# A change to a kernel

A Trainium2 kernel in raw Bass. Each change is traced through the code before it is run; then its result is given, and at the end why.

## The inputs

The reference program's inputs, by name, type and shape:

~~~text
L0_attn_x: float32 [2, 1024, 128]
L0_attn_time_decay: float32 [128]
L0_attn_time_first: float32 [128]
L0_attn_w_tk: float32 [128, 128]
L0_attn_w_tv: float32 [128, 128]
L0_attn_w_tr: float32 [128, 128]
L0_attn_w_ck: float32 [128, 512]
L0_attn_w_cv: float32 [512, 128]
L0_attn_w_cr: float32 [128, 128]
L0_attn_ln1_g: float32 [128]
L0_attn_ln1_b: float32 [128]
L0_attn_ln2_g: float32 [128]
L0_attn_ln2_b: float32 [128]
L0_attn_mix_k: float32 [1, 1, 128]
L0_attn_mix_v: float32 [1, 1, 128]
L0_attn_mix_r: float32 [1, 1, 128]
L0_attn_cmix_k: float32 [1, 1, 128]
L0_attn_cmix_r: float32 [1, 1, 128]
L0_ffn_gw1: float32 [32, 128]
L0_ffn_gb1: float32 [32]
L0_ffn_gw2: float32 [8, 32]
L0_ffn_gb2: float32 [8]
L0_ffn_qWm: float32 [128, 128]
L0_ffn_qU: float32 [8, 128, 16]
L0_ffn_qS: float32 [8, 16]
L0_ffn_qV: float32 [8, 16, 128]
L0_ffn_qb: float32 [128]
L0_ffn_kWm: float32 [128, 128]
L0_ffn_kU: float32 [8, 128, 16]
L0_ffn_kS: float32 [8, 16]
L0_ffn_kV: float32 [8, 16, 128]
L0_ffn_kb: float32 [128]
L0_ffn_vWm: float32 [128, 128]
L0_ffn_vU: float32 [8, 128, 16]
L0_ffn_vS: float32 [8, 16]
L0_ffn_vV: float32 [8, 16, 128]
L0_ffn_vb: float32 [128]
L0_ffn_oWm: float32 [128, 128]
L0_ffn_oU: float32 [8, 128, 16]
L0_ffn_oS: float32 [8, 16]
L0_ffn_oV: float32 [8, 16, 128]
L0_ffn_ob: float32 [128]
~~~

## The kernel

This version passes the check below. Parts that the changes do not touch are left out, as marked.

~~~python
import concourse.bass as bass
from concourse import mybir
from contextlib import ExitStack
B, T, C = 2, 1024, 128
P = 128
TILES = B * T // P
CHUNK = 512
CHUNKS = B * T // CHUNK
HEADS, HD = 16, 8
EXPERTS, RANK, GATE_H = 8, 16, 32
PAIRS = B * HEADS // 2
KEY_TILES = T // P
PARTS = 3
HALF = 64
MAX_ROW = 32
LEAD = 17
UNITS = 16
LEAD_UNITS = 8
TURN_PLACE = 4
SPLIT_STEP = 4
A_PLACES = 33
PV_BANK, A_BANK = 4, 5
WEFF_AT = ((5, 0), (6, 0), (7, 0), (7, 1))
CHUNK_ORDER = (0, 2, 1, 3)
MIX_SLOTS = 8
K_PARTS = (3, 3, 2)
SETS = 4
QUARTERS, QT = 4, 256
PRODUCT_STEP = {"mean": 17, "var": 18, "cr": 22, "ck0": 23, "ck1": 25, "ck2": 26, "ck3": 27, "cv": 29}
EPS = 1e-5
NEG_INF = -1e38
SCALE = float(HD) ** -0.5
COLS = ["ln1_g", "ln1_b", "ln2_g", "ln2_b", "mix_k", "mix_v", "mix_r", "cmix_k", "cmix_r",
        "decay", "first", "qb", "kb", "qS", "kS", "vS", "oS"]
MATS = ["qW", "kW", "vW", "oW", "qV", "kV", "vV", "oV", "qU", "kU", "vU", "oU",
        "tk", "tv", "tr", "cr", "ck0", "ck1", "ck2", "ck3", "cv0", "cv1", "cv2", "cv3"]
MOE = 12
def build(nc, x, cols, mats, rows, gw1, gb1, gw2, gb2, out):
    F32, BF16 = mybir.dt.float32, mybir.dt.bfloat16
    ALU, ACT, AX = mybir.AluOpType, mybir.ActivationFunctionType, mybir.AxisListType
    ctx = ExitStack()
    with ctx:
        def sb(name, shape, dt=F32):
            return ctx.enter_context(nc.sbuf_tensor(name, shape, dt))
        def sem(name):
            return ctx.enter_context(nc.semaphore(name))
# ... lines 47 to 60 left out
        RT = sb("RT", [P, B, T])
# ... lines 62 to 89 left out
        work = sb("work", [P, 2, CHUNKS, CHUNK])
        parts = sb("parts", [P, 2, PARTS, CHUNKS, CHUNK], BF16)
        ctx_T, den_T = (parts[:, t, 0:2, :, :].rearrange("p i n t -> p (i n t)").bitcast(F32).rearrange(
            "p (n t) -> p n t", t=CHUNK) for t in range(2))
        V = sb("V", [P, PAIRS, KEY_TILES, 2 * HD])
        q_main = sb("q_main", [P, SETS, T], BF16)
        k_main = sb("k_main", [P, SETS, T], BF16)
        q_tail = sb("q_tail", [P, 2, T], BF16)
        k_tail = sb("k_tail", [P, 2, T], BF16)
        quarter_in = sb("quarter_in", [P, CHUNKS, CHUNK])
        v_op = sb("v_op", [P, 2, KEY_TILES, 2, 32])
        probs = sb("probs", [P, 4, 2, CHUNK])
        neg_half = sb("neg_half", [P, 2, KEY_TILES * 2 * 2])
        neg_max = sb("neg_max", [P, 2, KEY_TILES * 2])
        max_rows = sb("max_rows", [2 * KEY_TILES, 2, P])
        max_res = sb("max_res", [2 * KEY_TILES, 2, P])
        zero_rows = sb("zero_rows", [2 * KEY_TILES, P])
        max_parts = sb("max_parts", [2 * KEY_TILES, 2, PARTS, P], BF16)
        ctx_sb = sb("ctx_sb", [P, 2, CHUNK])
        ctx_dram = nc.dram_tensor("ctx_dram", [PAIRS, P, CHUNK], F32).ap()
        banks = ctx.enter_context(nc.psum_tensor("banks", [P, 8, CHUNK], F32))
        def col(name):
            i = COLS.index(name)
            return col_sb[:, i:i + 1]
        def mat(name):
            return mat_sb[:, MATS.index(name), :]
        centred2 = sem("centred2")
        log_var_q = sem("log_var_q")
        cr_step = sem("cr_step")
        gated = sem("gated")
        relu_ready = sem("relu_ready")
        a_read = sem("a_read")
        max_parts_ready = sem("max_parts_ready")
        ctx_copied = sem("ctx_copied")
        moe_in = sem("moe_in")
        rest_in = sem("rest_in")
        cleared = sem("cleared")
        ones_set = sem("ones_set")
        v_ready = sem("v_ready")
        v_set = sem("v_set")
        b_ready = sem("b_ready")
        pv_done = sem("pv_done")
        final_ready = sem("final_ready")
        out_done = sem("out_done")
        consts = sem("consts")
        mean_w_ok = sem("mean_w_ok")
        ident_ok = sem("ident_ok")
        lower_ok = sem("lower_ok")
        zeros_ok = sem("zeros_ok")
        eps_ok = sem("eps_ok")
        run_set = sem("run_set")
        rt_ready = sem("rt_ready")
        keys_cleared = sem("keys_cleared")
        xn_ready = sem("xn_ready")
# ... lines 144 to 205 left out
        a_ready = sem("a_ready")
# ... lines 207 to 251 left out
        x1, sq2, xc2, rs2 = w1, d1, d2, d3
        kk = [lo_u, hi_u, lo_y, hi_y]
        ecr, gx = gate_q, rec
        run = sb("run", [P, 4, B, QT + 1])
        run_max, run_sum, run_acc, h2 = (run[:, i, :, :] for i in range(4))
        def bank(i):
            return banks[:, i, :]
        def columns_of(t, n):
            return t[:, n // 2, CHUNK * (n % 2):CHUNK * (n % 2 + 1)]
        def token_tiles(t):
            return t.rearrange("c (p k) -> c k p", k=CHUNK // P)
        def part_bank(j, b):
            return j // 2, 2 * b + j % 2
        fill_order = ["h0", "h1", "h2", "h3", "v0", "v1"] + [f"kvr{m}" for m in range(6)] + ["v2", "v3"]
        fill_order += [f"kvr{m}" for m in range(6, 12)]
        def fill_bank(name):
            return (4 + fill_order.index(name)) % 5
        def h_bank(u):
            return fill_bank(f"h{u}")
        def v_bank(n):
            return fill_bank(f"v{n}")
        def kvr_bank(m):
            return fill_bank(f"kvr{m}")
        def flat(t):
            return t[:, :, :].rearrange("p b t -> p (b t)")
        def places(first, last):
            return [divmod(n, A_PLACES) for n in range(first, last)]
        def unit_places(unit):
            at = 2 * unit + (2 * unit >= TURN_PLACE)
            return at, at + 1
        def place_of(k):
            u = k if k < TURN_PLACE else k - 1
            return u % 2, u // 4, u // 2 % 2
        def exists(it, pair, k):
            n = it * SETS + pair
            if not isinstance(n, int):
                return True
            return 1 <= n <= PAIRS if k == TURN_PLACE else n < PAIRS
        def a_count(it, pair, k):
            n = it * SETS + pair
            if isinstance(n, int) and n == 0:
                return k if k < TURN_PLACE else k - 1
            if isinstance(n, int) and n == PAIRS:
                return PAIRS * A_PLACES - 1
            return n * A_PLACES + k - 1
        turns, place_turns = [], []
        for t in range(SETS * KEY_TILES):
            here = []
            for half in range(2):
                ahead, unit = divmod(LEAD_UNITS + 2 * (t % KEY_TILES) + half, UNITS)
                pair = t // KEY_TILES + 1 + ahead
                here.append([(pair, k) for k in unit_places(unit)])
                if unit == TURN_PLACE // 2 - 1:
                    here[-1].append((pair, TURN_PLACE))
            place_turns.append((range(len(turns), len(turns) + len(here[0])),
                                range(len(turns) + len(here[0]), len(turns) + len(here[0]) + len(here[1]))))
            turns += here[0] + here[1]
            turns += [name for name, step in PRODUCT_STEP.items() if step == t]
        assert turns[0] == divmod(A_PLACES + LEAD, A_PLACES)
        assert (len(turns) + 1) % 3 == 0
        def product_bank(name):
            return turn_bank(turns.index(name))
        def turn_bank(turn):
            return bank(A_BANK + (turn + A_PLACES + LEAD - 1) % 3)
        taken_by = {"mean": (centred2, 1, 1), "var": (log_var_q, 1, 1), "cr": (cr_step, 2, 1),
                    "cv": (gated, 1, 1)}
        for i in range(4):
            taken_by[f"ck{i}"] = (relu_ready, 4, i + 1)
        def wait_for_bank(pe, it, turn):
            if turn < 3:
                pe.wait_ge(a_read, a_count(it, *turns[turn]) - 1)
                return
            turn -= 3
            while isinstance(turns[turn], tuple) and not exists(it, *turns[turn]):
                turn -= 3
            if isinstance(turns[turn], tuple):
                pe.wait_ge(a_read, a_count(it, *turns[turn]) + 1)
            else:
                taken, of, n = taken_by[turns[turn]]
                pe.wait_ge(taken, it * of + n)
        def program(eng, head, rest, tail):
            head(0, 0, 0)
            for p in range(PAIRS):
                rest(p, p % SETS, p // SETS)
                if p + 1 < PAIRS:
                    head(p + 1, (p + 1) % SETS, (p + 1) // SETS)
            tail()
        def first(p):
            return isinstance(p, int) and p == 0
        block = ctx.enter_context(nc.Block())
        @block.sync
        def _(sp):
            def head_parts(p, e, t):
                head, b = (2 * p + e) % HEADS, 2 * p // HEADS
                return parts[HD * head:HD * head + HD, t, :, 2 * b:2 * b + 2, :].rearrange("d i n t -> d i (n t)")
            def load_pair(p, s, heads=(0, 1)):
                for e in heads:
                    for i, used in enumerate(K_PARTS):
                        here = slice(HALF * e + PARTS * HD * i, HALF * e + PARTS * HD * i + used * HD)
                        sp.dma_start(q_main[here, s, :], head_parts(p, e, 0)[:, i:i + 1, :].to_broadcast([HD, used, T])
                                     ).then_inc(main_in[s][e], 16)
                        sp.dma_start(k_main[here, s, :], head_parts(p, e, 1)[:, 0:used, :]
                                     ).then_inc(main_in[s][e], 16)
            def load_tails(p, s):
                for e in range(2):
                    last = slice(HALF * e, HALF * e + HD)
                    sp.dma_start(q_tail[last, s, :], head_parts(p, e, 0)[:, 2, :]).then_inc(tail_in[s], 16)
                    sp.dma_start(k_tail[last, s, :], head_parts(p, e, 1)[:, 2, :]).then_inc(tail_in[s], 16)
            def place_max(p, s):
                sp.wait_ge(max_parts_ready, p + 1)
                for i in range(PARTS):
                    for e in range(2):
                        sp.dma_start(q_tail[HALF * e + MAX_ROW + i:HALF * e + MAX_ROW + i + 1, s % 2, :],
                                     max_parts[KEY_TILES * e:KEY_TILES * (e + 1), s % 2, i, :]
                                     ).then_inc(max_in[s % 2], 16)
            def stage_v(p, s):
                sp.dma_start(v_op[:, s % 2, :, :, :].rearrange("p k e w -> p (k e) w")[:, :, 0:HD],
                             V[:, bass.ds(p, 1), :, :].rearrange("p o k (e d) -> p (o k e) d", e=2)
                             ).then_inc(v_in[s % 2], 16)
            def store_ctx(p, s):
                sp.wait_ge(ctx_copied, p + 2)
                sp.dma_start(ctx_dram[bass.ds(p, 1), :, :].rearrange("o r t -> (o r) t"), ctx_sb[:, s % 2, :]
                             ).then_inc(ctx_out[s % 2], 16)
# ... lines 375 to 382 left out
            for j in range(CHUNKS):
                sp.wait_ge(part_ready[j], PARTS)
            load_pair(0, 0)
            load_tails(0, 0)
# ... lines 387 to 392 left out
            for j in range(CHUNKS):
                sp.wait_ge(part_ready[j], 2 * PARTS)
            sp.wait_ge(v_ready, CHUNKS)
            def head(p, j, it):
                if not first(p):
                    store_ctx(p - 1, (j - 1) % SETS)
            def rest(p, j, it):
                if not isinstance(p, int) or p + 3 < PAIRS:
                    sp.wait_ge(b_ready, p * 16 + 1)
                    load_pair(p + 3, (j + 3) % SETS, heads=(0,))
                if not isinstance(p, int) or p + 1 < PAIRS:
                    sp.wait_ge(pv_done, p * 8 + 1)
                    stage_v(p + 1, (j + 1) % SETS)
                    load_tails(p + 1, (p + 1) % 2)
                    place_max(p + 1, (j + 1) % SETS)
                if not isinstance(p, int) or p + 3 < PAIRS:
                    load_pair(p + 3, (j + 3) % SETS, heads=(1,))
            def load_contexts(b):
                for s in range(2):
                    sp.wait_ge(ctx_out[s], 16 * (PAIRS // 4) * (b + 1) + 1)
                for hs in range(2):
                    at = (b * (HEADS // 2) * 4 + hs) * 32 * CHUNK
                    head_step = 2 * 32 * CHUNK
                    sp.dma_start(den_T[:, 2 * b + hs, :], bass.AP(
                        ctx_dram.tensor, at + HD * CHUNK, [[head_step, HEADS], [0, HD], [1, CHUNK]])
                    ).then_inc(attn_in[2 * b + hs], 16)
                    sp.dma_start(ctx_T[:, 2 * b + hs, :], bass.AP(
                        ctx_dram.tensor, at, [[head_step, HEADS], [CHUNK, HD], [1, CHUNK]])
                    ).then_inc(attn_in[2 * b + hs], 16)
            def tail():
                load_contexts(0)
                store_ctx(PAIRS - 1, SETS - 1)
                load_contexts(1)
                ov = out.rearrange("b (n p k) c -> (b n) p k c", p=P, k=CHUNK // P)
                for n in range(CHUNKS):
                    sp.wait_ge(final_ready, n + 1)
                    sp.dma_start(ov[n], x_sb[:, 4 * n:4 * n + 4, :]).then_inc(out_done, 16)
                sp.wait_ge(out_done, 16 * CHUNKS)
            program(sp, head, rest, tail)
        @block.gpsimd
        def _(pool):
# ... lines 434 to 452 left out
            g.memset(run[:, 1, :, QT:QT + 1], 1.0)
            g.memset(run[:, 2:4, :, QT:QT + 1], 0.0).then_inc(run_set, 1)
            pool.nop().then_inc(rt_ready, 1)
            for s in range(2):
                g.memset(ctx_sb[:, s, 0:1], 0.0).then_inc(ctx_out[s], 1)
# ... lines 458 to 480 left out
            def shifted(n, by):
                at = 1 + CHUNK * (n % 2) - by
                return hT[:, n // 2, at:at + CHUNK]
            pool.wait_ge(x_transposed, CHUNKS)
            for u, n in enumerate(CHUNK_ORDER):
                pool.wait_ge(h_ready, max(u + 1, CHUNK_ORDER.index(n - n % 2) + 1))
                g.tensor_tensor(h_shift[n], shifted(n, 0), shifted(n, 1), ALU.subtract).then_inc(h_diff, 1)
                for m in range(3 * u, 3 * u + 3):
                    pool.wait_ge(h_scaled, m + 1)
                    g.tensor_tensor(mix_slot[m % MIX_SLOTS], mix_slot[m % MIX_SLOTS], shifted(n, 1), ALU.add
                                    ).then_inc(h_mixed, 1)
            pool.wait_ge(rows_in, 16)
            for n in range(CHUNKS):
                here = V[:, 8 * (n // 2):8 * (n // 2) + 8, 4 * (n % 2):4 * (n % 2) + 4, :]
                pool.wait_ge(v_read, n + 1)
                for k in range(CHUNK // P):
                    tc = 4 * (n % 2) + k
                    here = V[:, 8 * (n // 2):8 * (n // 2) + 8, tc, :]
                    last = g.tensor_tensor(here, here, vb_ob[:, 0:1, :].rearrange("p o (r w) -> p (o r) w", w=2 * HD),
                                           ALU.add)
                last.then_inc(v_ready, 1)
            pool.wait_ge(run_set, 1)
            def split_max(p, s, it=0, pair=0):
                rows_, res_ = max_rows[:, s % 2, :], max_res[:, s % 2, :]
                m0, m1, m2 = (max_parts[:, s % 2, i, :] for i in range(PARTS))
                transposed = a_count(it, pair + 1, TURN_PLACE) + 1
                pool.wait_ge(a_read, transposed)
                if not (isinstance(p, int) and p < 2):
                    pool.wait_ge(b_ready, (p - 1) * 16 + 1)
                g.tensor_tensor(m0, rows_, zero_rows[:, :], ALU.add).then_inc(max_part, 1)
                pool.wait_ge(max_part, p * 3 + 1)
                g.tensor_tensor(res_, rows_, m0, ALU.subtract).then_inc(max_part, 1)
                pool.wait_ge(max_part, p * 3 + 2)
                g.tensor_tensor(m1, res_, zero_rows[:, :], ALU.add).then_inc(max_part, 1)
                pool.wait_ge(max_part, p * 3 + 3)
                g.tensor_tensor(m2, res_, m1, ALU.subtract).then_inc(max_parts_ready, 1)
            def less_previous(cur, prev):
                g.tensor_tensor(dh[:, :, :], cur, prev, ALU.subtract).then_inc(shift_diff, 1)
            def mix(q, i, prev):
                pool.wait_ge(scaled_diff, q * 2 + i + 1)
                g.tensor_tensor(mix_in[i][:, :, :], mix_in[i][:, :, :], prev, ALU.add).then_inc(mixed, 1)
            def branch(t, q):
                if t == 1:
                    pool.wait_ge(rt_ready, q + 1)
                    ends = run[:, :, :, :].rearrange("p i b t -> p (i b) t")
                    g.tensor_tensor(ends[:, :, 0], ends[:, :, QT], zero_c[:, 0:1].to_broadcast([P, 4 * B]),
                                    ALU.add).then_inc(carried, 1)
                    for window, whole in ((k_q, k_of), (gate_q, gate_of), (v_q, v_of), (x_q, xnT[:, :, :])):
                        g.tensor_copy(window[:, :, :], whole[:, :, bass.ds(q * QT, QT)]).then_inc(windows, 1)
                if t == 3:
                    pool.wait_ge(run_max_ready, q * 2 + 2)
                    before, after = run_max[:, :, 0:QT], run_max[:, :, 1:]
                    for d, above, below in ((d1, before, after), (d2, k_q[:, :, :], after),
                                            (d3, before, k_q[:, :, :])):
                        g.tensor_tensor(d[:, :, :], above, below, ALU.subtract).then_inc(exponents, 1)
                if t == 9:
                    pool.wait_ge(exponents, q * 3 + 3)
                    pool.wait_ge(log_sum, q + 1)
                    g.tensor_tensor(d3[:, :, :], d3[:, :, :], ln_s[:, :, :], ALU.add).then_inc(pp_less_k, 1)
                if t == 11:
                    pool.wait_ge(weights_ready, q * 4 + 2)
                    pool.wait_ge(windows, q * 4 + 4)
                    g.tensor_tensor(ev[:, :, :], hi_u[:, :, :], v_q[:, :, :], ALU.mult).then_inc(ev_ready, 1)
                if t == 13:
                    pool.wait_ge(weights_ready, q * 4 + 4)
                    g.tensor_tensor(den[:, :, :], lo_y[:, :, :], hi_y[:, :, :], ALU.add).then_inc(den_ready, 1)
                    g.tensor_tensor(num[:, :, :], hi_y[:, :, :], v_q[:, :, :], ALU.mult).then_inc(y_terms, 1)
                if t == 14:
                    pool.wait_ge(log_den, q + 1)
                    g.tensor_tensor(den[:, :, :], den[:, :, :], gate_q[:, :, :], ALU.add).then_inc(log_both, 1)
                    pool.wait_ge(acc_ready, q * 2 + 2)
                    g.tensor_tensor(ev[:, :, :], lo_y[:, :, :], run_acc[:, :, 0:QT], ALU.mult).then_inc(y_terms, 1)
                    pool.wait_ge(y_terms, q * 2 + 2)
                    g.tensor_tensor(num[:, :, :], num[:, :, :], ev[:, :, :], ALU.add).then_inc(num_ready, 1)
                if t == 16:
                    pool.wait_ge(num_ready, q + 1)
                    pool.wait_ge(rec_ready, q + 1)
                    g.tensor_tensor(num[:, :, :], num[:, :, :], rec[:, :, :], ALU.mult).then_inc(ry_ready, 1)
                    pool.wait_ge(ry_ready, q + 1)
                    g.tensor_tensor(x1[:, :, :], num[:, :, :], x_q[:, :, :], ALU.add).then_inc(x1_ready, 1)
                if t == 17:
                    pool.wait_ge(centred2, q + 1)
                    g.tensor_tensor(sq2[:, :, :], xc2[:, :, :], xc2[:, :, :], ALU.mult).then_inc(squared2, 1)
                if t == 18:
                    pool.wait_ge(rs2_ready, q + 1)
                    g.tensor_tensor(h2[:, :, 1:], xc2[:, :, :], rs2[:, :, :], ALU.mult).then_inc(h2_hat, 1)
                if t == 19:
                    pool.wait_ge(h2_ready, q + 1)
                    pool.wait_ge(carried, q + 1)
                    less_previous(h2[:, :, 1:], h2[:, :, 0:QT])
                if t == 21:
                    for i in range(2):
                        mix(q, i, h2[:, :, 0:QT])
                if t == 30:
                    here = x_sb[:, 4 * q:4 * q + 4, :]
                    g.tensor_tensor(here, here, vb_ob[:, 1:2, :].to_broadcast([P, 4, C]), ALU.add
                                    ).then_inc(xob_ready, 1)
                for i in range(4):
                    if t != PRODUCT_STEP[f"ck{i}"]:
                        continue
                    pool.wait_ge(relu_ready, q * 4 + i + 1)
                    g.tensor_tensor(kk[i][:, :, :], kk[i][:, :, :], kk[i][:, :, :], ALU.mult).then_inc(kk_ready, 1)
            split_max(0, 0)
            pool.wait_ge(kvr_read, 3 * CHUNKS)
            pool.wait_ge(gate_ready, CHUNKS)
            def head(p, j, it):
                branch(j * KEY_TILES, it)
            def rest(p, j, it):
                for step in range(1, KEY_TILES):
                    branch(j * KEY_TILES + step, it)
                    if step == SPLIT_STEP and (not isinstance(p, int) or p + 1 < PAIRS):
                        split_max(p + 1, (j + 1) % SETS, it, j + 1)
            program(pool, head, rest, lambda: None)
        @block.scalar
        def _(act):
# ... lines 596 to 621 left out
            def keep_xnT(n):
                act.wait_ge(x_transposed, n + 1)
                a.copy(columns_of(xnT, n), bank(n)).then_inc(xnT_ready, 1)
            act.wait_ge(gate_h_ps, 1)
            act.wait_ge(small_in, 64)
# ... lines 627 to 638 left out
            act.wait_ge(moe_in, 16)
            a.activation(mat("qW"), mat("qW"), ACT.Copy, scale=SCALE).then_inc(q_scaled, 1)
            act.wait_ge(qb_ready, 2)
            def part(j, b, i):
                t, n = part_bank(j, b)
                act.wait_ge(left_ps[j], PARTS * b + i + 1)
                a.activation(parts[:, t, i, n, :], bank(j), ACT.Identity,
                             bias=col("kb") if t else qb_s[:, 0:1]).then_inc(part_ready[j], 1)
            for i in range(PARTS):
                for j in (0, 2):
                    part(j, 0, i)
            for u, n in enumerate(CHUNK_ORDER):
                act.wait_ge(h_transposed, u + 1)
                a.activation(hT[:, n // 2, 1 + CHUNK * (n % 2):1 + CHUNK * (n % 2 + 1)], bank(h_bank(u)), ACT.Identity,
                             bias=col("ln1_b"), scale=col("ln1_g")).then_inc(h_ready, 1)
            def keep_v(n):
                act.wait_ge(v_ps, n + 1)
                here = V[:, 8 * (n // 2):8 * (n // 2) + 8, 4 * (n % 2):4 * (n % 2) + 4, :]
                a.copy(here.rearrange("p r k w -> p k r w"), bank(v_bank(n)).rearrange(
                    "p (k r w) -> p k r w", k=CHUNK // P, w=2 * HD)).then_inc(v_read, 1)
            def scale_shift(u):
                act.wait_ge(h_diff, u + 1)
                for m in range(3 * u, 3 * u + 3):
                    if m >= MIX_SLOTS:
                        act.wait_ge(kvr_ps, m - MIX_SLOTS + 1)
                    a.activation(mix_slot[m % MIX_SLOTS], h_shift[CHUNK_ORDER[u]], ACT.Copy,
                                 scale=col("mix_" + "kvr"[m % 3])).then_inc(h_scaled, 1)
            def keep_kvr(u):
                n = CHUNK_ORDER[u]
                kept = ((k_all, ACT.Copy, 1.0), (v_all, ACT.Copy, 1.0), (gate_all, ACT.Exp, -1.0))
                for i, (there, func, scale) in enumerate(kept):
                    act.wait_ge(kvr_ps, 3 * u + i + 1)
                    a.activation(there[n], bank(kvr_bank(3 * u + i)), func, scale=scale).then_inc(kvr_read, 1)
                act.wait_ge(kvr_read, 3 * u + 3)
                a.activation(gate_all[n], gate_all[n], ACT.Ln, bias=1.0).then_inc(gate_ready, 1)
            keep_v(0)
            keep_v(1)
            scale_shift(0)
            scale_shift(1)
            keep_kvr(0)
            scale_shift(2)
            keep_kvr(1)
            scale_shift(3)
            keep_v(2)
            keep_v(3)
            keep_kvr(2)
            keep_kvr(3)
            for i in range(PARTS):
                for j in range(CHUNKS):
                    part(j, 1, i)
            weights = ((lo_u, -1.0, 0.0), (hi_u, 1.0, 0.0), (lo_y, -1.0, col("first")), (hi_y, 1.0, neg_first[:, :]))
            def branch(t, q):
                if t == 5:
                    for i, (d, w) in enumerate(((d1, w1), (d2, w2))):
                        act.wait_ge(exponents, q * 3 + i + 1)
                        a.activation(w[:, :, :], d[:, :, :], ACT.Exp, bias=col("decay")).then_inc(decays_ready, 1)
                if t == 8:
                    act.wait_ge(sum_ready, q * 2 + 2)
                    a.activation(ln_s[:, :, :], run_sum[:, :, 0:QT], ACT.Ln).then_inc(log_sum, 1)
                if 9 <= t < 13:
                    weight, sign, bias = weights[t - 9]
                    act.wait_ge(pp_less_k, q + 1)
                    a.activation(weight[:, :, :], d3[:, :, :], ACT.Relu, scale=sign, bias=bias).then_inc(clipped, 1)
                    act.wait_ge(clipped, q * 4 + t - 8)
                    a.activation(weight[:, :, :], weight[:, :, :], ACT.Exp, scale=-1.0).then_inc(weights_ready, 1)
                if t == 14:
                    act.wait_ge(den_ready, q + 1)
                    a.activation(den[:, :, :], den[:, :, :], ACT.Ln).then_inc(log_den, 1)
                if t == 15:
                    act.wait_ge(log_both, q + 1)
                    a.activation(rec[:, :, :], den[:, :, :], ACT.Exp, scale=-1.0).then_inc(rec_ready, 1)
                if t == PRODUCT_STEP["var"]:
                    act.wait_ge(var2_ps, q + 1)
                    a.activation(flat(rs2), product_bank("var"), ACT.Ln, bias=eps_c[:, 0:1]).then_inc(log_var_q, 1)
                    act.wait_ge(log_var_q, q + 1)
                    a.activation(rs2[:, :, :], rs2[:, :, :], ACT.Exp, scale=-0.5).then_inc(rs2_ready, 1)
                if t == 19:
                    act.wait_ge(h2_hat, q + 1)
                    a.activation(h2[:, :, 1:], h2[:, :, 1:], ACT.Identity, bias=col("ln2_b"), scale=col("ln2_g")
                    ).then_inc(h2_ready, 1)
                if t == 20:
                    act.wait_ge(shift_diff, q + 1)
                    for i, name in enumerate(("cmix_r", "cmix_k")):
                        a.activation(mix_in[i][:, :, :], dh[:, :, :], ACT.Copy, scale=col(name)
                        ).then_inc(scaled_diff, 1)
                for i in range(4):
                    if t == PRODUCT_STEP[f"ck{i}"]:
                        act.wait_ge(ck_ps, q * 4 + i + 1)
                        a.activation(flat(kk[i]), product_bank(f"ck{i}"), ACT.Relu).then_inc(relu_ready, 1)
                if t == PRODUCT_STEP["cr"]:
                    act.wait_ge(cr_ps, q + 1)
                    a.activation(flat(ecr), product_bank("cr"), ACT.Exp, scale=-1.0).then_inc(cr_step, 1)
                if t == 24:
                    act.wait_ge(cr_step, q * 2 + 1)
                    a.activation(ecr[:, :, :], ecr[:, :, :], ACT.Ln, bias=1.0).then_inc(cr_step, 1)
                if t == 28:
                    act.wait_ge(cr_step, q * 2 + 2)
                    a.activation(ecr[:, :, :], ecr[:, :, :], ACT.Exp, scale=-1.0).then_inc(cr_ready, 1)
            def exps(p, step):
                for h in range(2):
                    act.wait_ge(b_ready, p * 16 + 2 * step + h + 1)
                    a.activation(probs[:, (2 * step + h) % 4, :, :], banks[:, 2 * h:2 * h + 2, :],
                                 ACT.Exp).then_inc(b_read, 1)
            def copy_ctx(p, s, before):
                act.wait_ge(pv_done, (p + 1) * 8)
                act.wait_ge(ctx_out[s % 2], before * 16 + 1)
                a.copy(ctx_sb[:, s % 2, :], bank(PV_BANK)).then_inc(ctx_copied, 1)
            def head(p, j, it):
                exps(p, 0)
                if not first(p):
                    copy_ctx(p - 1, (j - 1) % SETS, it * 2 + (j - 1) // 2)
                branch(j * KEY_TILES, it)
            def rest(p, j, it):
                for step in range(1, KEY_TILES):
                    exps(p, step)
                    branch(j * KEY_TILES + step, it)
            def tail():
                copy_ctx(PAIRS - 1, SETS - 1, (PAIRS - 1) // 2)
                for n in range(CHUNKS):
                    act.wait_ge(attn_in[n], 32)
                    a.activation(den_T[:, n, :], den_T[:, n, :], ACT.Ln).then_inc(den_step, 1)
                    act.wait_ge(den_step, 2 * n + 1)
                    a.activation(den_T[:, n, :], den_T[:, n, :], ACT.Exp, scale=-1.0).then_inc(den_step, 1)
            program(act, head, rest, tail)
        @block.vector
        def _(dve):
            v = nc.vector
            v.memset(k_tail[:, :, :], 0.0).then_inc(keys_cleared, 1)
            def normalise(n):
                for i in range(4 * n, 4 * n + 4):
                    v.tensor_scalar(xn_tok[:, i, :], x_sb[:, i, :], moments[:, i, 0:1], rstd[:, i:i + 1],
                                    ALU.subtract, ALU.mult).then_inc(xn_ready, 1)
            def measure(n):
                dve.wait_ge(x_in[n], 16)
                for i in range(4 * n, 4 * n + 4):
                    v.bn_stats(stats[:, i, :], x_sb[:, i, :]).then_inc(stats_ready, 1)
                for i in range(4 * n, 4 * n + 4):
                    dve.wait_ge(stats_ready, i + 1)
                    v.bn_aggr(moments[:, i, :], stats[:, i, :]).then_inc(moments_ready, 1)
# ... lines 778 to 790 left out
            def link(ins):
                ins.then_inc(gate_chain, 1)
                chain[0] += 1
                dve.wait_ge(gate_chain, chain[0])
# ... lines 795 to 823 left out
            def scale_u(i):
                for b in range(B):
                    v.tensor_scalar(u_s[:, i, b, :], mat("qkvo"[i] + "U"), sg[:, i, b:b + 1], None, ALU.mult
                                    ).then_inc(us_ready, 1)
            scale_u(0)
            scale_u(1)
            def add_main(i):
                dve.wait_ge(weff_ps, i + 1)
                at, half = WEFF_AT[i]
                v.tensor_tensor(w_eff[:, i, :, :], bank(at)[:, B * P * half:B * P * (half + 1)].rearrange(
                    "p (b o) -> p b o", b=B), mat("qkvo"[i] + "W").rearrange("p (u o) -> p u o", u=1).to_broadcast(
                    [P, B, P]), ALU.add).then_inc(weff_ready, 1)
            dve.wait_ge(q_scaled, 2)
            add_main(0)
            add_main(1)
            scale_u(2)
            scale_u(3)
            def part(j, b, i):
                t, n = part_bank(j, b)
                dve.wait_ge(left_ps[j], PARTS * b + i + 1)
                v.tensor_scalar(parts[:, t, i, n, :], bank(j), col("kb") if t else qb_s[:, 0:1], None, ALU.add
                                ).then_inc(part_ready[j], 1)
            dve.wait_ge(qb_ready, 2)
            part(1, 0, 0)
            part(3, 0, 0)
            part(1, 0, 1)
            dve.wait_ge(weff_ps, 4)
            add_main(2)
            add_main(3)
            part(3, 0, 1)
            part(1, 0, 2)
            part(3, 0, 2)
            def scan(q, out_, c0, c1, op0, op1, done):
                for b in range(B):
                    data1 = c1.to_broadcast([P, QT]) if c1 is not None and len(c1.shape) == 2 else c1[:, b, :]
                    v.tensor_tensor_scan(out_[:, b, 1:], c0[:, b, :], data1, out_[:, b, 0:1], op0, op1
                    ).then_inc(done, 1)
            def branch(t, q):
                if t == 2:
                    dve.wait_ge(carried, q + 1)
                    dve.wait_ge(windows, q * 4 + 1)
                    scan(q, run_max, k_q, col("decay"), ALU.max, ALU.add, run_max_ready)
                if t == 6:
                    dve.wait_ge(decays_ready, q * 2 + 2)
                    scan(q, run_sum, w1, w2, ALU.mult, ALU.add, sum_ready)
                if t == 12:
                    dve.wait_ge(ev_ready, q + 1)
                    scan(q, run_acc, lo_u, ev, ALU.mult, ALU.add, acc_ready)
                if t == PRODUCT_STEP["mean"]:
                    dve.wait_ge(mean2_ps, q + 1)
                    v.tensor_tensor(flat(xc2), flat(x1), product_bank("mean"), ALU.subtract).then_inc(centred2, 1)
                if t == PRODUCT_STEP["cv"]:
                    dve.wait_ge(cr_ready, q + 1)
                    dve.wait_ge(cv_ps, q + 1)
                    v.tensor_tensor(flat(gx), product_bank("cv"), flat(ecr), ALU.mult).then_inc(gated, 1)
                    dve.wait_ge(gated, q + 1)
                    v.tensor_tensor(RT[:, :, bass.ds(q * QT, QT)], x1[:, :, :], gx[:, :, :], ALU.add
                    ).then_inc(rt_ready, 1)
            def read_place(it, pair, k, src):
                if not exists(it, pair, k):
                    return
                n, s, pair_n = a_count(it, pair, k), pair % 2, it * SETS + pair
                if k == TURN_PLACE:
                    if not isinstance(pair_n, int) or pair_n >= 2:
                        dve.wait_ge(max_parts_ready, pair_n - 1)
                    dve.wait_ge(a_ready, n + 1)
                    v.tensor_copy(max_rows[:, (s + 1) % 2, :], src[0:2 * KEY_TILES, 0:P]).then_inc(a_read, 1)
                    return
                e, c, h = place_of(k)
                u = 16 * e + 2 * c + h
                dve.wait_ge(a_ready, n + 1)
                v.tensor_reduce(neg_half[:, s, u:u + 1], src, axis=AX.X, op=ALU.max, negate=True
                ).then_inc(a_read, 1)
                if k == A_PLACES - 1:
                    dve.wait_ge(a_read, n + 1)
                    v.tensor_reduce(neg_max[:, s, :], neg_half[:, s, :].rearrange("p (c h) -> p c h", h=2),
                                    axis=AX.X, op=ALU.min).then_inc(half_combined, 1)
            for pair, k in places(0, A_PLACES + LEAD):
                read_place(0, pair, k, bank(A_BANK + a_count(0, pair, k) % 3))
            def one_step(t, it):
                for turn in (*place_turns[t][0], *place_turns[t][1]):
                    read_place(it, *turns[turn], turn_bank(turn))
                branch(t, it)
            def head(p, j, it):
                one_step(j * KEY_TILES, it)
            def rest(p, j, it):
                for step in range(1, KEY_TILES):
                    one_step(j * KEY_TILES + step, it)
            def tail():
                dve.wait_ge(xob_ready, CHUNKS)
                for b in range(B):
                    for n in (2 * b, 2 * b + 1):
                        dve.wait_ge(attn_in[n], 32)
                        dve.wait_ge(den_step, 2 * n + 2)
                        v.tensor_tensor(ctx_T[:, n, :], ctx_T[:, n, :], den_T[:, n, :], ALU.mult
                        ).then_inc(attn_ready, 1)
                    for n in (2 * b, 2 * b + 1):
                        dve.wait_ge(final_ps, n + 1)
                        here = x_sb[:, 4 * n:4 * n + 4, :].rearrange("p k c -> p (k c)")
                        v.tensor_tensor(here, here, bank(n), ALU.add).then_inc(final_ready, 1)
            program(dve, head, rest, tail)
        @block.tensor
        def _(pe):
# ... lines 927 to 936 left out
            def turn_x(n):
                for k in range(CHUNK // P):
                    last = nc.tensor.transpose(token_tiles(bank(n))[:, k, :], xn_tok[:, 4 * n + k, :], ident[:, :])
                last.then_inc(x_transposed, 1)
            pe.wait_ge(pooled_ready, 1)
# ... lines 942 to 952 left out
            def expert_weights(i):
                at, half = WEFF_AT[i]
                pe.wait_ge(us_ready, 2 * i + 2)
                mm(bank(at)[:, B * P * half:B * P * (half + 1)], mat("qkvo"[i] + "V"),
                   u_s[:, i, :, :].rearrange("p b o -> p (b o)"), start=True, stop=True).then_inc(weff_ps, 1)
            def project(j, b):
                t, n = part_bank(j, b)
                pe.wait_ge(xnT_ready, CHUNKS if b else j + 1)
                mm(bank(j), w_eff[:, t, b, :], columns_of(xnT, n), start=True, stop=True).then_inc(left_ps[j], 1)
            def take_part(j, b, i):
                t, n = part_bank(j, b)
                pe.wait_ge(part_ready[j], PARTS * b + i + 1)
                mm(bank(j), neg_ident[:, :], parts[:, t, i, n, :], start=False, stop=True,
                   skip_group_check=True).then_inc(left_ps[j], 1)
# ... lines 967 to 986 left out
            def bank_free(name):
                u = fill_order.index(name)
                if fill_bank(name) < 4:
                    pe.wait_ge(part_ready[fill_bank(name)], PARTS)
                if u < 5:
                    return
                read = fill_order[:u - 4]
                for what, done in (("h", h_ready), ("v", v_read), ("kvr", kvr_read)):
                    count = sum(r.rstrip("0123456789") == what for r in read)
                    if count:
                        pe.wait_ge(done, count)
            def turn_h(u):
                n = CHUNK_ORDER[u]
                bank_free(f"h{u}")
                pe.wait_ge(h_tok_ready, u + 1)
                for k in range(CHUNK // P):
                    last = nc.tensor.transpose(token_tiles(bank(h_bank(u)))[:, k, :], h_tok[:, 4 * n + k, :], ident[:, :])
                last.then_inc(h_transposed, 1)
            def values_of(n):
                bank_free(f"v{n}")
                pe.wait_ge(weff_ready, 3)
                for k in range(CHUNK // P):
                    at = CHUNK * (n % 2) + P * k
                    last = mm(bank(v_bank(n))[:, P * k:P * k + P], xnT[:, n // 2, at:at + P], w_eff[:, 2, n // 2, :],
                              start=True, stop=True)
                last.then_inc(v_ps, 1)
            def mix_product(m):
                bank_free(f"kvr{m}")
                pe.wait_ge(rest_in, 16)
                pe.wait_ge(h_mixed, m + 1)
                mm(bank(kvr_bank(m)), mat("t" + "kvr"[m % 3]), mix_slot[m % MIX_SLOTS], start=True, stop=True
                   ).then_inc(kvr_ps, 1)
# ... lines 1019 to 1025 left out
            pe.wait_ge(ones_set, 1)
            def fill_place(it, pair, k, dst):
                s = pair % SETS
                if k == TURN_PLACE:
                    pe.wait_ge(half_combined, it * SETS + pair)
                    nc.tensor.transpose(dst[0:2 * KEY_TILES, 0:P], neg_max[:, (pair + 1) % 2, :],
                                        ident[:, :]).then_inc(a_ready, 1)
                    return
                e, c, h = place_of(k)
                if k < 2:
                    pe.wait_ge(main_in[s][e], (it + pair // SETS + 1) * 96)
                mm(dst, q_main[HALF * e:HALF * (e + 1), s, P * c:P * c + P],
                   k_main[HALF * e:HALF * (e + 1), s, CHUNK * h:CHUNK * h + CHUNK],
                   start=True, stop=True).then_inc(a_ready, 1)
            def between(n):
                if n in (3, 5, 7):
                    mix_product(3 + (n - 3) // 2)
                if n in (9, 11):
                    values_of(2 + (n - 9) // 2)
                if n in (13, 15, 17, 19, 21, 23):
                    mix_product(6 + (n - 13) // 2)
                if n in (25, 27, 29, 31):
                    j = (n - 25) // 2
                    if j == 0:
                        pe.wait_ge(kvr_read, 3 * CHUNKS)
                        pe.wait_ge(v_read, CHUNKS)
                    project(j, 1)
                if 34 <= n < 42:
                    i, j = divmod(n - 34, CHUNKS)
                    take_part(j, 1, i)
            for pair, k in places(0, A_PLACES + LEAD):
                if not exists(0, pair, k):
                    continue
                n = a_count(0, pair, k)
                if n >= 3:
                    pe.wait_ge(a_read, n - 2)
                fill_place(0, pair, k, bank(A_BANK + n % 3))
                between(n)
            for j in range(CHUNKS):
                pe.wait_ge(part_ready[j], 2 * PARTS)
            def fill_turn(it, turn):
                if exists(it, *turns[turn]):
                    wait_for_bank(pe, it, turn)
                    fill_place(it, *turns[turn], turn_bank(turn))
            def product(q, name):
                turn = turns.index(name)
                dst = turn_bank(turn)
                wait_for_bank(pe, q, turn)
                def columns(weights, moving, start=True, stop=True):
                    for g in range(0, P, 32):
                        last = mm(dst[g:g + 32, :], weights[:, g:g + 32], moving, start=start, stop=stop)
                    return last
                if name == "mean":
                    pe.wait_ge(x1_ready, q + 1)
                    columns(mean_w, flat(x1)).then_inc(mean2_ps, 1)
                elif name == "var":
                    pe.wait_ge(squared2, q + 1)
# ... lines 1083 to 1086 left out
                elif name == "cv":
# ... lines 1088 to 1090 left out
                    last.then_inc(cv_ps, 1)
                else:
                    pe.wait_ge(mixed, q * 2 + 2)
                    columns(mat(name), flat(mix_in[1])).then_inc(ck_ps, 1)
            def scores(p, s, step, h):
                if not (first(p) and step == 0):
                    pe.wait_ge(b_read, p * 16 + 2 * step + h - 1)
                for q_rows, k_rows, used in ((q_main, k_main, HALF), (q_tail, k_tail, MAX_ROW + PARTS)):
                    for e in range(2):
                        at = s if q_rows is q_main else s % 2
                        last = mm(bank(2 * h + e), k_rows[HALF * e:HALF * e + used, at, P * step:P * step + P],
                                  q_rows[HALF * e:HALF * e + used, at, CHUNK * h:CHUNK * h + CHUNK],
                                  start=(q_rows is q_main), stop=(q_rows is q_tail))
                last.then_inc(b_ready, 1)
            def values(p, s, step):
                pe.wait_ge(b_read, p * 16 + 2 * step + 2)
                for e in range(2):
                    for h in range(2):
                        g = 32 * (2 * e + h)
                        last = mm(banks[g:g + 32, PV_BANK, :], v_op[:, s % 2, step, e, :],
                                  probs[:, (2 * step + h) % 4, e, :], start=(step == 0), stop=(step == KEY_TILES - 1))
                last.then_inc(pv_done, 1)
            def one_step(p, j, it, step):
                t = j * KEY_TILES + step
                todo = place_turns[t]
                for turn in todo[0]:
                    fill_turn(it, turn)
                if step == 0:
                    pe.wait_ge(tail_in[p % 2], (p // 2 + 1) * 64)
                    pe.wait_ge(max_in[j % 2], (it * 2 + j // 2 + 1) * 32 * PARTS)
                scores(p, j, step, 0)
                scores(p, j, step, 1)
# ... lines 1123 to 1134 left out
            def head(p, j, it):
                one_step(p, j, it, 0)
            def rest(p, j, it):
                for step in range(1, KEY_TILES):
                    one_step(p, j, it, step)
            def tail():
                values(PAIRS - 1, SETS - 1, KEY_TILES - 1)
                pe.wait_ge(b_read, PAIRS * 2 * KEY_TILES)
                pe.wait_ge(rt_ready, QUARTERS + 1)
                for n in range(CHUNKS):
                    for k in range(4):
                        mm(bank(n)[:, P * k:P * k + P], token_tiles(columns_of(RT, n))[:, k, :], ident[:, :],
                           start=(k == 0), stop=False)
                for n in range(CHUNKS):
                    pe.wait_ge(attn_ready, n + 1)
                    for k in range(4):
                        last = mm(bank(n)[:, P * k:P * k + P], token_tiles(ctx_T[:, n, :])[:, k, :],
                                  w_eff[:, 3, n // 2, :], start=False, stop=(k == 3))
                    last.then_inc(final_ps, 1)
            program(pe, head, rest, tail)
def kernel(**inputs):
# ... lines 1156 to 1158 left out
    def arr(name):
        return np.asarray(inputs[name])
# ... lines 1161 to 1185 left out
    args = [nc.dram_tensor(n, v.shape, mybir.dt.from_np(v.dtype), kind="ExternalInput").ap()
            for n, v in arrays.items()]
    out = nc.dram_tensor("out_0_dram", (B, T, C), mybir.dt.float32, kind="ExternalOutput").ap()
# ... lines 1189 to 1192 left out
~~~

## The check

Each version is built for the chip and then run in the instruction-level simulator with its race detector on. The run must end, and the outputs must be finite and agree with the reference within bounds. A version can fail by a data race, a semaphore race, a deadlock, NaN or inf, wrong values, a read of memory that it has not written, or a refusal by the build. The simulator fills memory that was never written with NaN and refuses most reads of bytes that still belong to an earlier tile. The race detector takes semaphore waits and drains, with what follows from them, as order. Queue order serves between TensorE's matmuls and transposes, except in the row-tile case below; on another engine it does not order a compute instruction's write after an earlier compute instruction's read, whatever the distance. It also counts as data races, when nothing orders them, two engines on one PSUM bank and 32-partition quadrant, reads included; two matmuls from different row tiles of one tiling mode into one bank and quadrant; and two Pool instructions in which different Q7 cores both read or both write the same 16 partitions, the cores being counted from each operand's start partition. A wait on an engine's compute instruction covers its earlier compute instructions. Most reads of SBUF or PSUM bytes last written under another tensor's name are refused, padding included.

## Change 1, to the kernel above

~~~diff
--- before.py
+++ after.py
@@ -119,6 +119,7 @@
         gated = sem("gated")
         relu_ready = sem("relu_ready")
         a_read = sem("a_read")
+        turn_read = sem("turn_read")
         max_parts_ready = sem("max_parts_ready")
         ctx_copied = sem("ctx_copied")
         moe_in = sem("moe_in")
@@ -294,6 +295,11 @@
             if isinstance(n, int) and n == PAIRS:
                 return PAIRS * A_PLACES - 1
             return n * A_PLACES + k - 1
+        fill_seq = [(n, k) for n in range(PAIRS + 1) for k in range(A_PLACES) if exists(0, n, k)]
+        def read_of(at):
+            n, k = fill_seq[at]
+            turned = sum(place[1] == TURN_PLACE for place in fill_seq[:at + 1])
+            return (turn_read, turned) if k == TURN_PLACE else (a_read, at + 1 - turned)
         turns, place_turns = [], []
         for t in range(SETS * KEY_TILES):
             here = []
@@ -319,13 +325,13 @@
             taken_by[f"ck{i}"] = (relu_ready, 4, i + 1)
         def wait_for_bank(pe, it, turn):
             if turn < 3:
-                pe.wait_ge(a_read, a_count(it, *turns[turn]) - 1)
+                pe.wait_ge(*read_of(a_count(it, *turns[turn]) - 2))
                 return
             turn -= 3
             while isinstance(turns[turn], tuple) and not exists(it, *turns[turn]):
                 turn -= 3
             if isinstance(turns[turn], tuple):
-                pe.wait_ge(a_read, a_count(it, *turns[turn]) + 1)
+                pe.wait_ge(*read_of(a_count(it, *turns[turn])))
             else:
                 taken, of, n = taken_by[turns[turn]]
                 pe.wait_ge(taken, it * of + n)
@@ -503,8 +509,7 @@
             def split_max(p, s, it=0, pair=0):
                 rows_, res_ = max_rows[:, s % 2, :], max_res[:, s % 2, :]
                 m0, m1, m2 = (max_parts[:, s % 2, i, :] for i in range(PARTS))
-                transposed = a_count(it, pair + 1, TURN_PLACE) + 1
-                pool.wait_ge(a_read, transposed)
+                pool.wait_ge(turn_read, p + 1)
                 if not (isinstance(p, int) and p < 2):
                     pool.wait_ge(b_ready, (p - 1) * 16 + 1)
                 g.tensor_tensor(m0, rows_, zero_rows[:, :], ALU.add).then_inc(max_part, 1)
@@ -572,6 +577,9 @@
                     for i in range(2):
                         mix(q, i, h2[:, :, 0:QT])
                 if t == 30:
+                    pool.wait_ge(gated, q + 1)
+                    g.tensor_tensor(RT[:, :, bass.ds(q * QT, QT)], x1[:, :, :], gx[:, :, :], ALU.add
+                                    ).then_inc(rt_ready, 1)
                     here = x_sb[:, 4 * q:4 * q + 4, :]
                     g.tensor_tensor(here, here, vb_ob[:, 1:2, :].to_broadcast([P, 4, C]), ALU.add
                                     ).then_inc(xob_ready, 1)
@@ -651,6 +659,11 @@
                 act.wait_ge(h_transposed, u + 1)
                 a.activation(hT[:, n // 2, 1 + CHUNK * (n % 2):1 + CHUNK * (n % 2 + 1)], bank(h_bank(u)), ACT.Identity,
                              bias=col("ln1_b"), scale=col("ln1_g")).then_inc(h_ready, 1)
+            def copy_turned(n, src):
+                if n >= 2:
+                    act.wait_ge(max_parts_ready, n - 1)
+                act.wait_ge(a_ready, fill_seq.index((n, TURN_PLACE)) + 1)
+                a.copy(max_rows[:, (n + 1) % 2, :], src[0:2 * KEY_TILES, 0:P]).then_inc(turn_read, 1)
             def keep_v(n):
                 act.wait_ge(v_ps, n + 1)
                 here = V[:, 8 * (n // 2):8 * (n // 2) + 8, 4 * (n % 2):4 * (n % 2) + 4, :]
@@ -683,7 +696,10 @@
             keep_v(3)
             keep_kvr(2)
             keep_kvr(3)
-            for i in range(PARTS):
+            for j in range(CHUNKS):
+                part(j, 1, 0)
+            copy_turned(1, bank(A_BANK + fill_seq.index((1, TURN_PLACE)) % 3))
+            for i in (1, 2):
                 for j in range(CHUNKS):
                     part(j, 1, i)
             weights = ((lo_u, -1.0, 0.0), (hi_u, 1.0, 0.0), (lo_y, -1.0, col("first")), (hi_y, 1.0, neg_first[:, :]))
@@ -734,6 +750,11 @@
                 if t == 28:
                     act.wait_ge(cr_step, q * 2 + 2)
                     a.activation(ecr[:, :, :], ecr[:, :, :], ACT.Exp, scale=-1.0).then_inc(cr_ready, 1)
+            def turned_step(p, j, it, step):
+                for turn in (*place_turns[j * KEY_TILES + step][0], *place_turns[j * KEY_TILES + step][1]):
+                    pair, k = turns[turn]
+                    if k == TURN_PLACE and exists(it, pair, k):
+                        copy_turned(it * SETS + pair, turn_bank(turn))
             def exps(p, step):
                 for h in range(2):
                     act.wait_ge(b_ready, p * 16 + 2 * step + h + 1)
@@ -745,12 +766,14 @@
                 a.copy(ctx_sb[:, s % 2, :], bank(PV_BANK)).then_inc(ctx_copied, 1)
             def head(p, j, it):
                 exps(p, 0)
+                turned_step(p, j, it, 0)
                 if not first(p):
                     copy_ctx(p - 1, (j - 1) % SETS, it * 2 + (j - 1) // 2)
                 branch(j * KEY_TILES, it)
             def rest(p, j, it):
                 for step in range(1, KEY_TILES):
                     exps(p, step)
+                    turned_step(p, j, it, step)
                     branch(j * KEY_TILES + step, it)
             def tail():
                 copy_ctx(PAIRS - 1, SETS - 1, (PAIRS - 1) // 2)
@@ -876,18 +899,11 @@
                     dve.wait_ge(cr_ready, q + 1)
                     dve.wait_ge(cv_ps, q + 1)
                     v.tensor_tensor(flat(gx), product_bank("cv"), flat(ecr), ALU.mult).then_inc(gated, 1)
-                    dve.wait_ge(gated, q + 1)
-                    v.tensor_tensor(RT[:, :, bass.ds(q * QT, QT)], x1[:, :, :], gx[:, :, :], ALU.add
-                    ).then_inc(rt_ready, 1)
             def read_place(it, pair, k, src):
                 if not exists(it, pair, k):
                     return
                 n, s, pair_n = a_count(it, pair, k), pair % 2, it * SETS + pair
                 if k == TURN_PLACE:
-                    if not isinstance(pair_n, int) or pair_n >= 2:
-                        dve.wait_ge(max_parts_ready, pair_n - 1)
-                    dve.wait_ge(a_ready, n + 1)
-                    v.tensor_copy(max_rows[:, (s + 1) % 2, :], src[0:2 * KEY_TILES, 0:P]).then_inc(a_read, 1)
                     return
                 e, c, h = place_of(k)
                 u = 16 * e + 2 * c + h
@@ -895,7 +911,7 @@
                 v.tensor_reduce(neg_half[:, s, u:u + 1], src, axis=AX.X, op=ALU.max, negate=True
                 ).then_inc(a_read, 1)
                 if k == A_PLACES - 1:
-                    dve.wait_ge(a_read, n + 1)
+                    dve.wait_ge(*read_of(n))
                     v.tensor_reduce(neg_max[:, s, :], neg_half[:, s, :].rearrange("p (c h) -> p c h", h=2),
                                     axis=AX.X, op=ALU.min).then_inc(half_combined, 1)
             for pair, k in places(0, A_PLACES + LEAD):
@@ -1058,7 +1074,7 @@
                     continue
                 n = a_count(0, pair, k)
                 if n >= 3:
-                    pe.wait_ge(a_read, n - 2)
+                    pe.wait_ge(*read_of(n - 3))
                 fill_place(0, pair, k, bank(A_BANK + n % 3))
                 between(n)
             for j in range(CHUNKS):
~~~

### Trace

1. Hunks in order.
 - New semaphore `turn_read`.
 - `fill_seq` and `read_of(at)` map a fill index to either `turn_read` or `a_read` with a count.
 - `wait_for_bank` uses `read_of`, for banks 5 to 7.
 - `split_max` waits for `turn_read` at `p + 1`.
 - Pool at `t == 30` waits for `gated` and writes the `RT` slice from `x1` and `gx`, incrementing `rt_ready`.
 - ACT gains `copy_turned`, which copies PSUM to `max_rows`. It is called once in the prologue, between `part(j, 1, 0)` and the other parts, and later through `turned_step` after `exps`.
 - DVE loses the RT add with its `gated` wait, and the turn-place copy with its `max_parts_ready` and `a_ready` waits.
 - The DVE wait before `neg_max` and the PE prologue wait use `read_of`.

2. Does `a_count` equal the index in `fill_seq`? Pair 0 has 32 entries, because `1 <= n` drops its place 4. Pairs 1 to 15 have 33 each, and pair 16 only place 4. That is 32 + 495 = 527, plus one, so indices run 0 to 527. `a_count` gives (1,0) -> 32, (1,4) -> 36, (16,4) -> `PAIRS * A_PLACES - 1` = 527. They match. `read_of(36)` is (`turn_read`, 1), `read_of(35)` is (`a_read`, 36), `read_of(37)` is (`a_read`, 37) and `read_of(527)` is (`turn_read`, 16). DVE alone increments `a_read` and ACT alone increments `turn_read`, each in queue order, so no count can be met by a mixture.

3. The old single count covered all older reads; does the split lose one? In the PE prologue, fill n takes bank 5 + n % 3 and waits for the reader of n-3, its exact predecessor. Fill 39 waits for `turn_read` 1, the reader of index 36 in bank 5.
 In the loop, turns from 3 up wait for the existing predecessor three places back. Turns 0 to 2 wait for index n-2. The last turns of an iteration (t=31) are pair 5, k = 13, 14, 15, 16, and the next turns 0, 1, 2 are k = 17, 18, 19 of that pair. Turn 0 waits for k=15 and turn 1 for k=16, their bank predecessors since `(len(turns) + 1) % 3 == 0`. Turn 2 follows k=14 in its bank and waits for k=17's DVE read, which covers the earlier DVE read of k=14. None of the three waits names a turn place. For iteration 0, indices 49, 50, 51 wait for 47, 48, 49, covering 46, 47, 48, all DVE reads.

4. Where does the turn place fall? Unit 1 needs 8 + 2*(t%8) + half = 17, so t%8 = 4, half 1: steps 4, 12, 20, 28, after k=2 and k=3. Its successor three turns on is k=7, filled in the next step under `read_of`. At it=3, t=20 the turn is (16,4) and the later fills do not exist. `cr` sits 9 turns after it, walks back past two absent turns and waits for (`turn_read`, 16). `ck0` walks back to (15,30) and gets an `a_read` count. Index 527 stays inside the list.

5. Prologue deadlock? ACT's `part(j, 1, 0)` waits for `left_ps[j]` 4, which `project(j, 1)` gives after fills 25, 27, 29, 31. Those need only reads before the turn. Then `take_part` after fills 34 to 37 needs `part_ready[j]` 4, already given before `copy_turned(1, ...)`. That copy needs `a_ready` 37, from the fill of index 36, which needs `half_combined` 1 from DVE's index 31. After fill 38, `take_part(0, 1, 1)` needs `part_ready[0]` 5, which ACT produces after the copy, whose fill is already issued. Fill 39 then sees `turn_read` 1. The cycle does not close.

6. Loop deadlock? At p, step 4, ACT runs `exps(p, 4)` first, so `b_read` for step 4 is given. It then waits for turn n = p+2. PE's fill there needs k=1's bank read by DVE in that step and `half_combined` n, from k=32 read at step 3. At t=28 the fill of k=2 follows `ck3` and needs `relu_ready`, issued by ACT in branch 27, before this copy. Products fall on 17, 18, 22, 23, 25, 26, 27, 29, never on a turn step. Lines 1123 to 1134 of the PE step are left out; their place for the second half of the fills and for `values` is not guessed at. `values` needs `exps` counts, and the copy stands after the exps of its own step.
 The copy also waits for `max_parts_ready` n-1 = p+1. Pool did `split_max(p)` at step 4 of p-1, or in its prologue for p=0. Pool's `split_max(p + 1)` waits for `turn_read` p+2, this very copy, and its `b_ready` wait p*16+1 is already past. At p=14 both ask for the sixteenth copy, which exists.

7. Is `max_rows` safe? Copy n writes slot (n+1)%2; `split_max(p)` with n = p+1 reads slot p%2, the same. The older reader of the slot is `split_max(n - 3)`, and ACT waits for `max_parts_ready` n-1, later than its n-2. The copy reads partitions 0 to 15, columns 0 to 127, exactly what the transpose writes. The Trainium skill's PSUM page lets ScalarE read PSUM at any dtype, and the output is fp32 SBUF. ACT's read is bracketed by PE: `a_ready` before it, `turn_read` before the next fill of the bank, so ACT and DVE do not meet in one bank.

8. The removed DVE `a_ready` wait: did it guard `neg_max` or `neg_half`? The transpose for pair m+1 reads the slot of pair m. DVE next writes `neg_half` in that slot at pair m+2, k=0, after waiting for an `a_ready` count above the transpose's. The transpose itself waited for `half_combined`, so DVE's earlier read of `neg_half` is ordered too. `neg_max` is rewritten later still. The wait `read_of(n)` at k=32 names the final half-max: (`a_read`, 32) for pair 0 and (`a_read`, 64) for pair 1. Closed by the remaining `dve.wait_ge(a_ready, n + 1)`.

9. The RT add on Pool: are the inputs ready? `gated` q+1 covers the `gx` write. `x1` was written by Pool itself at t=16; `x1_ready` goes to PE, then `mean2_ps` to DVE, and DVE's later `gated` returns to Pool, so the Q7 cores are ordered. All operands are SBUF and start at partition 0.

10. Can anything overwrite the inputs early? `x1` is `w1`, next written by ACT at t=5 after `exponents`, which Pool issues after the add. `gx` is `rec`, next written by ACT at t=15 after Pool's `log_both`. `gate_q` (as `ecr`) is rewritten by Pool at t=1; DVE's read of it is the instruction that increments `gated`, already waited for. DVE's next `gx` write waits for `cr_ready`, after that chain.
 `rt_ready` is 1 from the nop and gains one per quarter. Pool at t=1 waits for q+1, given by its own earlier add; PE's tail waits for 5 = 1 + 4. All increments are now from Pool. The four RT slices are disjoint. No DVE instruction after `gated` relied on the removed self-wait; PE releases the `cv` bank through `gated`.

11. Weighing. The riskiest new access is ACT's read of the turned bank with its write of `max_rows`. It is closed by `act.wait_ge(a_ready, fill_seq.index((n, TURN_PLACE)) + 1)` and the `max_parts_ready` wait, with PE and Pool held on `turn_read`. The RT move is closed by `pool.wait_ge(gated, q + 1)`. The remaining doubt is an unprinted waiter on the changed `a_read` count. The forecast is that the version ends with correct values.

Verdict before the run: it passes the check (chance of passing: 88 in 100).

### Result

The version passed the check. It also gave the right result on a Trainium2 chip.

## Why change 1 passed

A near version deadlocked:

~~~text
DeadlockException: Deadlock detected!
simulate(): machine quiescent with 59 timeline(s) still parked — deadlock:
  core 0 I-107: parked on SemWait { wait: SyncWait { sync_type: semaphore, id: 107, ant_name: Some("max_parts_ready"), wait_mode: sem_ge_imm, wait_value: Some(1), wait_reg: None }, receive_overhead_ns: 0 }
  core 0 I-1138: parked on SemWait { wait: SyncWait { sync_type: semaphore, id: 214, ant_name: Some("left_ps1"), wait_mode: sem_ge_imm, wait_value: Some(6), wait_reg: None }, receive_overhead_ns: 8 }
[cut]
~~~

From that version to this one:

~~~diff
--- before.py
+++ after.py
@@ -660,4 +660,9 @@
                 a.activation(hT[:, n // 2, 1 + CHUNK * (n % 2):1 + CHUNK * (n % 2 + 1)], bank(h_bank(u)), ACT.Identity,
                              bias=col("ln1_b"), scale=col("ln1_g")).then_inc(h_ready, 1)
+            def copy_turned(n, src):
+                if n >= 2:
+                    act.wait_ge(max_parts_ready, n - 1)
+                act.wait_ge(a_ready, fill_seq.index((n, TURN_PLACE)) + 1)
+                a.copy(max_rows[:, (n + 1) % 2, :], src[0:2 * KEY_TILES, 0:P]).then_inc(turn_read, 1)
             def keep_v(n):
                 act.wait_ge(v_ps, n + 1)
@@ -692,5 +697,8 @@
             keep_kvr(2)
             keep_kvr(3)
-            for i in range(PARTS):
+            for j in range(CHUNKS):
+                part(j, 1, 0)
+            copy_turned(1, bank(A_BANK + fill_seq.index((1, TURN_PLACE)) % 3))
+            for i in (1, 2):
                 for j in range(CHUNKS):
                     part(j, 1, i)
@@ -743,10 +751,4 @@
                     act.wait_ge(cr_step, q * 2 + 2)
                     a.activation(ecr[:, :, :], ecr[:, :, :], ACT.Exp, scale=-1.0).then_inc(cr_ready, 1)
-            def copy_turned(n, src):
-                if n >= 2:
-                    act.wait_ge(max_parts_ready, n - 1)
-                act.wait_ge(a_ready, fill_seq.index((n, TURN_PLACE)) + 1)
-                a.copy(max_rows[:, (n + 1) % 2, :], src[0:2 * KEY_TILES, 0:P]).then_inc(turn_read, 1)
-            copy_turned(1, bank(A_BANK + fill_seq.index((1, TURN_PLACE)) % 3))
             def turned_step(p, j, it, step):
                 for turn in (*place_turns[j * KEY_TILES + step][0], *place_turns[j * KEY_TILES + step][1]):
~~~

The change could most easily have broken in the ACT prologue. `fill_seq` puts place (1, 4) at index 36, bank 5. Fill 39 takes the same bank, and PE holds it with `pe.wait_ge(*read_of(n - 3))`, which is `turn_read` at 1. That read is now on ACT, which also serves `left_ps` and `part_ready`. The call `copy_turned(1, ...)` stands after the four `part(j, 1, 0)` and before the parts of `for i in (1, 2)`. It needs only fill 36, and PE reaches fill 36 once it has `part_ready` 4 for banks 0 and 1.

The near version made the call after all the parts. ACT passed `part(0, 1, 2)`, since `take_part(0, 1, 1)` follows fill 38. It then parked in `part(1, 1, 2)` on `left_ps1` at 6, as the message prints. That increment is in `take_part(1, 1, 1)`, which follows fill 39. Fill 39 waited for the copy, which stood behind that wait in ACT's program. Pool's `split_max(0, 0)` then lacked `turn_read` 1, which explains the sync queue's likely `place_max(0, 0)` wait on `max_parts_ready` at 1. The PE wait itself is not in the printed message. The deciding rule comes from the code: each engine meets its waits in program order, and here they form a cycle.

The trace in hindsight. The forecast was right. Step 5 decided it: it placed the copy between the `part_ready` 4 group and the later parts, and followed fills 36, 38 and 39. It did not name the wait that would close the cycle, `left_ps[1]` at 6. Step 6 left the unprinted PE lines open, and the last step left open an unprinted waiter on `a_read`; the pass settles both for the simulator, and the separate chip run gave the right result.

To carry over. When a PSUM read moves to another engine, list that engine's waits queued before the read, and check that none needs an instruction that the producer issues only after the freed bank's next fill.
